# A change to a kernel

A Trainium2 kernel in raw Bass for eight cores. Each change is traced through the code before it is run; then its result is given, and at the end why.

## The inputs

From the reference program:

~~~python
kernel_name = 'mk_adj_preln_d1_adj_r2_3d3795'
_drawn_inputs = setup_inputs
def setup_inputs(seed: int=0):
    np.random.seed(seed)
    _w = jnp.asarray
    def _rec_inputs():
        import jax
        import jax.numpy as jnp
        _gk = jax.random.key(seed)
        x = -1.394e-06 + 0.9999 * jax.random.normal(jax.random.fold_in(_gk, 1), (8192, 256), jnp.float32)
        _a = jax.random.bernoulli(jax.random.fold_in(_gk, 2), 0.000488281, (8192, 8192))
        _a = jnp.logical_or(_a, jnp.swapaxes(_a, -1, -2))
        _a = jnp.logical_or(_a, jnp.eye(8192, dtype=bool))
        adj = _a.astype(jnp.int32)
        return (x, adj)
    x, adj = _rec_inputs()
    def _L0_gnn_setup():
        import jax, jax.numpy as jnp
        import numpy as np
        N = 4096
        IN_F = 256
        OUT_F = 256
        ALPHA = 0.2
        NEG_BIG = -9000000000000000.0
        key = jax.random.key(seed)
        k1, k2, k3, k4 = jax.random.split(key, 4)
        adjacency = jax.random.randint(k1, (N, N), 0, 2, dtype=jnp.int32)
        features = jax.random.normal(k2, (N, IN_F), dtype=jnp.float32)
        W = jax.random.normal(k3, (IN_F, OUT_F), dtype=jnp.float32) * (1.0 / np.sqrt(IN_F))
        attn = jax.random.normal(k4, (2 * OUT_F, 1), dtype=jnp.float32) * 0.05
        return {'adjacency': adjacency, 'features': features, 'W': W, 'attn': attn}
    _L0_gnn_all = _L0_gnn_setup()
    _L0_gnn_in = {k: v for k, v in _L0_gnn_all.items() if k in ('W', 'attn')}
    del _L0_gnn_all
    return {'x': x, 'adj': adj, 'L0_gnn_W': _L0_gnn_in['W'], 'L0_gnn_attn': _L0_gnn_in['attn']}
def setup_inputs(seed=0):
    import zlib
    import numpy as np
    out = dict(_drawn_inputs(seed))
    spreads = {}
    factors = {}
    for name, (base, spread) in spreads.items():
        noise = np.random.default_rng([zlib.crc32(name.encode()), seed]).standard_normal(out[name].shape)
        drawn = base * np.exp(spread * noise) if base else spread * noise
        out[name] = jnp.asarray(drawn.astype(out[name].dtype))
    for name, factor in factors.items():
        out[name] = (out[name] * factor).astype(out[name].dtype)
    return out
~~~

## The kernel

This version passes the check below. Parts that the changes do not touch are left out, as marked.

~~~python
import math
from contextlib import ExitStack
import numpy as np
import concourse.bass as bass
import concourse.mybir as mybir
FP32 = mybir.dt.float32
FP16 = mybir.dt.float16
BF16 = mybir.dt.bfloat16
I32 = mybir.dt.int32
ALU = mybir.AluOpType
ACT = mybir.ActivationFunctionType
AX = mybir.AxisListType
CORES = 8
PART = 128
N, F, O = 8192, 256, 256
ROWS = N // CORES
OWN = ROWS // PART
TILES = N // PART
GROUP = OWN
GROUPS = TILES // GROUP
KC = F // PART
PAIR = 2
PAIRS = TILES // PAIR
SLOPE = 0.2
LN_EPS = 1e-5
MASKED = 9e15
WEIGHT_SCALE = 64.0
VALUE_SCALE = 1024.0
SCORE_MOST = 5.9
SCORE_LEAST = -7.7
RDEN_MOST = 1.0
EDGE = 2.0 ** 96
REST_BITS = 13
X_RING, ADJ_RING, MASK_RING, WORD_RING, VALUE_RING = 2, 4, 6, 8, 3
MASK_LEAD = 4
HELD, HELD_BEFORE, HELD_BEFORE_FIRST = 5, 1, 3
BY_ACT = (2, 5) + (4,) * (GROUPS - 2)
ACT_OUTS = 4
NORM_STEPS = 2
PACK_STEPS = 3
WARM_FIRST, WARM_SECOND, WARM_THIRD = 12, 14, 8
CHUNK = 1024
CHUNKS = N // CHUNK
FOURS = TILES // 4
def build_program(nc):
    x_dram = nc.dram_tensor("x_nodes", [GROUPS, PART, GROUP, F], FP32, kind="ExternalInput").ap()
    adj_dram = nc.dram_tensor("adj_columns", [PAIRS, PART, PAIR, ROWS], I32, kind="ExternalInput").ap()
    adj_row_dram = nc.dram_tensor("adj_rows", [OWN, PART, N], I32, kind="ExternalInput").ap()
    w_dram = nc.dram_tensor("w_rows", [PART, KC, O], FP32, kind="ExternalInput").ap()
    score_dram = nc.dram_tensor("w_columns_attn", [PART, KC * F + 2 * KC], FP32, kind="ExternalInput").ap()
    out_dram = nc.dram_tensor("out_rows", [OWN, PART, O], FP32, kind="ExternalOutput").ap()
    s2_dram = nc.dram_tensor("s2_row", [TILES, PART], FP32, kind="Internal").ap()
    ctx = ExitStack()
    with ctx:
        def sb(name, shape, dt):
            return ctx.enter_context(nc.sbuf_tensor(name, shape, dt))
        def sem(name):
            return ctx.enter_context(nc.semaphore(name))
        ident = sb("ident", [PART, PART], FP32)
        ones = sb("ones", [PART, PART], FP32)
        neg_half = sb("neg_half", [PART, GROUP], FP32)
        ln_weight = sb("ln_weight", [PART, 1], FP32)
        ln_value = sb("ln_value", [PART, 1], FP32)
        w_sb = sb("w_sb", [PART, KC, O], FP32)
        score_sb = sb("score_sb", [PART, KC * F + 2 * KC], FP32)
        wT_sb = score_sb[:, 0:KC * F].rearrange("p (c f) -> p c f", c=KC)
        attn_col = score_sb[:, KC * F:].rearrange("p (c a) -> p c a", c=KC)
        wa_bc = sb("wa_bc", [PART, 2, F], FP32)
        x_own = sb("x_own", [PART, GROUP, F], FP32)
        stats = sb("stats", [PART, TILES, 6], FP32)
        mean_var = sb("mean_var", [PART, TILES, 2], FP32)
# ... lines 72 to 86 left out
        r_high = sb("r_high", [PART, OWN], FP32)
        r_word = sb("r_word", [PART, OWN], FP32)
        r_bc = sb("r_bc", [PART, ROWS], FP32)
        dot_out = sb("dot_out", [PART, GROUP, F], BF16)
        rden = sb("rden", [PART, OWN], FP32)
        mean_rows = sb("mean_rows", [PART, 2, F], FP32)
        mean_T = sb("mean_T", [PART, 2, KC * PART], FP32)
        neg_part = sb("neg_part", [PART, 2, O], FP32)
        exp_part = sb("exp_part", [PART, 2, O], FP32)
        x_plus = sb("x_plus", [PART, 2, O], FP32)
        out_rows = sb("out_rows_sb", [PART, OWN, O], FP32)
        extremes = sb("extremes", [PART, 4], FP32)
        within = sb("within", [PART, 4], FP32)
        all_within = sb("all_within", [PART, 1], FP32)
        over_any = sb("over_any", [PART, 1], I32)
        s2T = sb("s2T", [TILES, PART], FP32)
        shift = sb("shift", [PART, TILES], FP32)
        neg_max = sb("neg_max", [PART, 2], FP32)
        g_den = sb("g_den", [PART, 2], FP32)
        WORDS = {"x": X_RING * GROUP * F, "centred": 2 * GROUP * F, "adj": ADJ_RING * PAIR * ROWS,
                 "mask": MASK_RING * ROWS // 2, "word": WORD_RING * ROWS,
                 "value": VALUE_RING * GROUP * (F + 2)}
        GENERAL = TILES * F + 2 * N + 4 * CHUNK + 2 * 4 * PART
# ... lines 110 to 114 left out
        def part_of(name):
            return arena[:, start[name]:start[name] + WORDS[name]]
# ... lines 117 to 123 left out
        HIGH, REST = 0, 1
# ... lines 125 to 136 left out
        def high_half(words):
            return words.bitcast(FP16).rearrange("p (t two) -> p t two", two=2)[:, :, 1]
        def rest_half(words):
            return words.bitcast(FP16).rearrange("p (t two) -> p t two", two=2)[:, :, 0]
        acc = [ctx.enter_context(nc.psum_tensor(f"acc{t}", [PART, 512], FP32)) for t in range(OWN)]
        ps_r = [acc[0], acc[OWN // 2]]
        ps_wa = [acc[2][:, 0:F], acc[3][:, 0:F]]
        ps_within = acc[0][:, F:F + 1]
        const_ready = sem("const_ready")
        w_loaded = sem("w_loaded")
        attn_loaded = sem("attn_loaded")
        x_first = [sem(f"x_first{i}") for i in range(GROUP // 2)]
        x_loaded = [sem(f"x_loaded{i}") for i in range(X_RING)]
        adj_loaded = [sem(f"adj_loaded{i}") for i in range(ADJ_RING)]
        wa_done = sem("wa_done")
# ... lines 152 to 176 left out
        word_ready = sem("word_ready")
        word_used = sem("word_used")
        row_summed = sem("row_summed")
        rden_ready = sem("rden_ready")
        mean_rows_ready = sem("mean_rows_ready")
        mean_T_done = sem("mean_T_done")
        mean_T_ready = sem("mean_T_ready")
        h_done = sem("h_done")
        neg_ready = sem("neg_ready")
        exp_part_ready = sem("exp_part_ready")
        x_plus_ready = sem("x_plus_ready")
        out_ready = sem("out_ready")
        out_stored = sem("out_stored")
        check_step = sem("check_step")
        within_ready = sem("within_ready")
        within_summed = sem("within_summed")
# ... lines 193 to 212 left out
        g_meanT_ready = sem("g_meanT_ready")
# ... lines 214 to 219 left out
        def x_tile(j):
            return x_own[:, j, :] if j < GROUP else x_ring[:, (j // GROUP - 1) % X_RING, j % GROUP, :]
        def group_of(n):
            return slice(n * GROUP, (n + 1) * GROUP)
        def load_flag(eng):
            eng.wait_ge(over_ready, 1)
            return eng.value_load(over_any[0:1, 0:1], min_val=0, max_val=1)
        def in_general(eng, flag, hinted, general):
            eng.wait_ge(out_stored, 16 * OWN)
            name = f"general_{eng.engine.value}"
            eng.br_eq(flag, 0, on_true=name + "_end", on_false=name).branch_hint(hinted, "LikelyTaken")
            with nc.body(name, valid_engines=[eng.engine]):
                general()
                eng.br(name + "_end")
            nc.switch_bb(name + "_end")
        def act_measured(n):
            return sum(BY_ACT[:n])
        PARTS = ((0, GROUP // 2), (GROUP // 2, GROUP)) + tuple((n * GROUP, (n + 1) * GROUP) for n in range(1, GROUPS))
        PART_STARTS = {first: p for p, (first, _) in enumerate(PARTS)}
        def tiles_of(p):
            return slice(*PARTS[p])
        def last_part(n):
            return n + 1
        def chain_before(n):
            return n * NORM_STEPS + (n + 1 if n else 0) * PACK_STEPS
        def chain_normed(p):
            return p * PACK_STEPS + max(p, 1) * NORM_STEPS
        FIRST_STEPS = (GROUP - BY_ACT[0]) // 2
        VALUES_IN = ((0, 1), (2,), (3,), (4,), (5,), (6,), (7,), ())
        HIGHS_IN = ((0, 1, 2), (3,), (4,), (5,), (6,), (7,), (), ())
        ACT_MEASURED_IN = (((), (3,), (4,), (), (), (), (), ()),) \
            + (((0,), (1,), (2,), (3,), (), (), (), ()),) * (GROUPS - 1)
        MEASURED_IN = (((), (), (5,), (6, 7), (), (), (), ()),) \
            + (((4,), (5,), (6,), (7,), (), (), (), ()),) * (GROUPS - 1)
        OWN_DOTTED_BEFORE, OWN_DOTTED_AT = (4, 5), (6, 7)
        SCORED_AT, PACK_AT = 1, 2
        CENTRED_IN = ((), (), (), (0, 1), (2, 3), (4, 5), (6, 7), ())
        DOTTED_IN = ((), (), (), (), (0, 1), (2, 3), (4, 5), (6, 7))
        block = ctx.enter_context(nc.Block())
        @block.sync
        def _(sync):
            def load_x(n):
                if n - X_RING >= 1:
                    sync.wait_ge(centred_ready, (n - X_RING + 1) * GROUP)
                sync.dma_start(x_ring[:, (n - 1) % X_RING, :, :], x_dram[n]).then_inc(x_loaded[(n - 1) % X_RING], 16)
            def load_adj(m):
                if m >= ADJ_RING:
                    sync.wait_ge(mask_ready, (m - ADJ_RING + 1) * PAIR)
                sync.dma_start(adj_ring[:, m % ADJ_RING, :, :], adj_dram[m]).then_inc(adj_loaded[m % ADJ_RING], 16)
# ... lines 269 to 272 left out
            load_adj(0)
            sync.dma_start(w_sb[:, :, :], w_dram).then_inc(w_loaded, 16)
            per_group = GROUP // PAIR
            for m in range(1, PAIRS):
# ... lines 277 to 281 left out
            for t in range(OWN):
                if t == OWN - 1:
                    flag = load_flag(sync)
                sync.wait_ge(out_ready, t + 1)
                sync.dma_start(out_dram[t], out_rows[:, t, :]).then_inc(out_stored, 16)
            def general():
                for n in range(GROUPS):
                    sync.dma_start(g_feat[:, group_of(n), :], x_dram[n]).then_inc(g_x_loaded, 16)
                sync.wait_ge(g_s2T_ready, 1)
                sync.dma_start(s2_dram, s2T[:, :]).then_inc(g_s2_stored, 16)
                sync.wait_ge(g_s2_stored, 16)
                s2_row = s2_dram.rearrange("(one t) p -> one (t p)", one=1)
                sync.dma_start(g_s2, s2_row.to_broadcast([PART, N])).then_inc(g_s2_loaded, 16)
                for t in range(OWN):
                    for c in range(CHUNKS):
                        n = CHUNKS * t + c
                        if n:
                            sync.wait_ge(g_adj_read, n)
                        sync.dma_start(g_adj, adj_row_dram[t][:, c * CHUNK:(c + 1) * CHUNK]).then_inc(g_adj_loaded, 16)
                    sync.wait_ge(g_out_ready, t + 1)
                    sync.dma_start(out_dram[t], out_rows[:, 0, :]).then_inc(g_out_stored, 16)
                    sync.wait_ge(g_out_stored, 16 * t + 16)
# ... lines 304 to 319 left out
        def _(act):
            def make_mask(j):
                m = j // PAIR
                if j % PAIR == 0:
                    act.wait_ge(adj_loaded[m % ADJ_RING], 16 * (m // ADJ_RING + 1))
                if j >= MASK_RING:
                    act.wait_ge(word_ready, j - MASK_RING + 1)
                nc.scalar.activation(mask[:, j % MASK_RING, :], adj_ring[:, m % ADJ_RING, j % PAIR, :], ACT.Relu,
                                     scale=EDGE).then_inc(mask_ready, 1)
            def mean_by_act(n, k):
                if n == 0:
                    act.wait_ge(x_first[k // 2], 16)
                elif k == 0:
                    act.wait_ge(x_loaded[(n - 1) % X_RING], 16 * ((n - 1) // X_RING + 1))
                j, count = n * GROUP + k, act_measured(n) + k
                if count >= ACT_OUTS:
                    act.wait_ge(act_squares_ready, count - ACT_OUTS + 1)
                nc.scalar.activation(act_out[:, count % ACT_OUTS, :], x_tile(j), ACT.Copy, scale=-1.0 / F,
                                     accum_out=neg_mean[:, j:j + 1]).then_inc(act_mean_ready, 1)
            def squares_by_act(n, k):
                j, count = n * GROUP + k, act_measured(n) + k
                act.wait_ge(act_mean_ready, count + 1)
                nc.scalar.activation(act_out[:, count % ACT_OUTS, :], x_tile(j), ACT.Square, bias=neg_mean[:, j:j + 1],
                                     accum_out=sum_sq[:, j:j + 1]).then_inc(act_squares_ready, 1)
            def centre(n, k):
                if k < BY_ACT[n]:
                    act.wait_ge(act_mean_ready, act_measured(n) + k + 1)
                elif n == 0:
                    act.wait_ge(mean_ready, (k - BY_ACT[0]) // 2 + 1)
                elif k == BY_ACT[n]:
                    act.wait_ge(mean_ready, FIRST_STEPS + n)
                if n >= 2 and k == 0:
                    act.wait_ge(value_ready, (n - 1) * GROUP)
                j = n * GROUP + k
                nc.scalar.activation(centred[:, n % 2, k, :], x_tile(j), ACT.Relu, bias=neg_mean[:, j:j + 1]) \
                    .then_inc(centred_ready, 1)
            def exps(p):
                act.wait_ge(s2_ready, p + 1)
                nc.scalar.activation(u_all[:, tiles_of(p)], s2_all[:, tiles_of(p)], ACT.Exp,
                                     bias=ln_weight[:, 0:1], scale=1.0 - SLOPE).then_inc(exp_ready, 1)
                nc.scalar.activation(d_all[:, tiles_of(p)], s2_all[:, tiles_of(p)], ACT.Exp,
                                     bias=ln_value[:, 0:1], scale=SLOPE).then_inc(exp_ready, 1)
            def value_high(n, k):
                j = n * GROUP + k
                if j in PART_STARTS:
                    act.wait_ge(scale_ready, PART_STARTS[j] + 1)
                if n >= VALUE_RING:
                    act.wait_ge(word_used, j - VALUE_RING * GROUP + 1)
                nc.scalar.activation(values[:, n % VALUE_RING, k, HIGH, 0:F], centred[:, n % 2, k, :], ACT.Copy,
                                     scale=value_scale[:, j:j + 1]).then_inc(high_ready, 1)
            def keep_wa(a):
                act.wait_ge(wa_done, a + 1)
                nc.scalar.activation(wa_bc[:, a, :], ps_wa[a], ACT.Copy).then_inc(wa_ready, 1)
            def keep_r(half):
                rows = slice(half * ROWS // 2, (half + 1) * ROWS // 2)
                act.wait_ge(r_spread, half + 1)
                nc.scalar.activation(r_bc[:, rows], ps_r[half][:, :], ACT.Copy).then_inc(r_ready, 1)
            for k in range(BY_ACT[0]):
                mean_by_act(0, k)
# ... lines 379 to 405 left out
            for g in range(GROUPS):
                n = g + 1
                if g == GROUPS // 2:
                    hinted = act.mark_branch_hint_location()
                for k in range(GROUP):
                    j = g * GROUP + k
                    if g == 0 and k == SCORED_AT:
                        exps(1)
                    if n < GROUPS:
                        for i in ACT_MEASURED_IN[g][k]:
                            mean_by_act(n, i)
                    for i in HIGHS_IN[k]:
                        if g > 0 or k > 0:
                            value_high(g, i)
                    if n < GROUPS:
# ... lines 421 to 426 left out
                    if j + MASK_LEAD < TILES:
                        make_mask(j + MASK_LEAD)
            def mean_of(t):
                act.wait_ge(rden_ready, t + 1)
                if t >= 2:
                    act.wait_ge(mean_T_done, t - 1)
                nc.scalar.activation(mean_rows[:, t % 2, :], acc[t][:, 0:F], ACT.Copy, scale=rden[:, t:t + 1]) \
                    .then_inc(mean_rows_ready, 1)
            def elu_neg(t):
                act.wait_ge(h_done, t + 1)
                if t >= 2:
                    act.wait_ge(out_ready, t - 1)
                nc.scalar.activation(neg_part[:, t % 2, :], acc[t][:, F:F + O], ACT.Relu, scale=-1.0) \
                    .then_inc(neg_ready, 1)
            def elu_exp(t):
                act.wait_ge(neg_ready, t + 1)
                nc.scalar.activation(exp_part[:, t % 2, :], neg_part[:, t % 2, :], ACT.Exp, scale=-1.0) \
                    .then_inc(exp_part_ready, 1)
            for t in range(OWN + 1):
                if t < OWN:
                    mean_of(t)
                if t > 0:
                    elu_neg(t - 1)
                    elu_exp(t - 1)
            flag = load_flag(act)
            def general():
                act.wait_ge(g_x_loaded, 16 * GROUPS)
                act.wait_ge(g_shift_ready, 1)
                for j in range(TILES):
                    last = nc.scalar.activation(g_feat[:, j, :], g_feat[:, j, :], ACT.Relu, bias=shift[:, j:j + 1],
                                                scale=rstd[:, j:j + 1])
                last.then_inc(g_feat_ready, 1)
                for t in range(OWN):
                    act.wait_ge(g_max_ready, t + 1)
                    nc.scalar.activation(g_score, g_score, ACT.Exp, bias=neg_max[:, 1:2], accum_out=g_den[:, 0:1]) \
                        .then_inc(g_w_ready, 1)
                    act.wait_ge(g_h_done, t + 1)
                    nc.scalar.activation(neg_part[:, 0, :], acc[3][:, 0:O], ACT.Relu, scale=-1.0) \
                        .then_inc(g_neg_ready, 1)
                    act.wait_ge(g_neg_ready, t + 1)
                    nc.scalar.activation(exp_part[:, 0, :], neg_part[:, 0, :], ACT.Exp, scale=-1.0) \
                        .then_inc(g_exp_ready, 1)
            in_general(act, flag, hinted, general)
        @block.vector
        def _(dve):
            def measure(n, k):
                j = n * GROUP + k
                if n == 0 and k % 2 == 0:
                    dve.wait_ge(x_first[k // 2], 16)
                if n > 0 and k == BY_ACT[n]:
                    dve.wait_ge(x_loaded[(n - 1) % X_RING], 16 * ((n - 1) // X_RING + 1))
                nc.vector.bn_stats(stats[:, j, :], x_tile(j)).then_inc(stats_done, 1)
            def means(first, end, step):
                groups_begun = (end - 1) // GROUP + 1
                dve.wait_ge(stats_done, end - act_measured(groups_begun))
                for j in range(first, end):
                    last = nc.vector.bn_aggr(mean_var[:, j, :], stats[:, j, :])
                last.then_inc(aggregated, 1)
                dve.wait_ge(aggregated, step + 1)
                nc.vector.tensor_scalar(neg_mean[:, first:end], mean_var[:, first:end, 0], -1.0, None, ALU.mult) \
                    .then_inc(mean_ready, 1)
            def means_of_group(n):
                means(n * GROUP + BY_ACT[n], (n + 1) * GROUP, FIRST_STEPS + n - 1)
# ... lines 490 to 506 left out
            def dot(n, k, a, raw, dotted, place):
                j = n * GROUP + k
                dve.wait_ge(centred_ready, j + 1)
                nc.vector.scalar_tensor_tensor(out=dot_out[:, place, :], in0=centred[:, n % 2, k, :], scalar=1.0,
                                               in1=wa_bc[:, a, :], op0=ALU.mult, op1=ALU.mult,
                                               accum_out=raw[:, j:j + 1]).then_inc(dotted, 1)
            def dot_s2(n, k):
                if n == 0:
                    dve.wait_ge(s1_dotted, k + 1)
                else:
                    dve.wait_ge(s2_dotted, (n - 1) * GROUP + k + 1)
                dot(n, k, 1, raw_s2, s2_dotted, k)
            def finish_s2(p):
                dve.wait_ge(s2_dotted, PARTS[p][1])
                dve.wait_ge(rstd_ready, max(p, 1))
                nc.vector.tensor_tensor(s2_all[:, tiles_of(p)], raw_s2[:, tiles_of(p)], rstd[:, tiles_of(p)],
                                        ALU.mult).then_inc(s2_ready, 1)
            def cut(high, whole):
                return nc.vector.tensor_scalar(high.bitcast(I32), whole.bitcast(I32), REST_BITS, REST_BITS,
                                               ALU.logical_shift_right, ALU.logical_shift_left)
# ... lines 527 to 544 left out
            def value_rest(n, k):
                j = n * GROUP + k
                if j in PART_STARTS:
                    dve.wait_ge(chain_step, chain_normed(PART_STARTS[j]) + PACK_STEPS)
                dve.wait_ge(high_ready, j + 1)
                nc.vector.scalar_tensor_tensor(out=values[:, n % VALUE_RING, k, REST, 0:F],
                                               in0=centred[:, n % 2, k, :], scalar=value_scale[:, j:j + 1],
                                               in1=values[:, n % VALUE_RING, k, HIGH, 0:F],
                                               op0=ALU.mult, op1=ALU.subtract).then_inc(value_ready, 1)
            def weigh(j, rows=slice(0, ROWS), ready=word_ready):
                if j in PART_STARTS:
                    dve.wait_ge(u_word_ready, 2 * PART_STARTS[j] + 2)
                dve.wait_ge(mask_ready, j + 1)
                if j >= WORD_RING:
                    dve.wait_ge(word_used, j - WORD_RING + 1)
                nc.vector.scalar_tensor_tensor(out=word[:, j % WORD_RING, rows], in0=r_bc[:, rows],
                                               scalar=u_word[:, j:j + 1], in1=mask[:, j % MASK_RING, rows],
                                               op0=ALU.max, op1=ALU.min).then_inc(ready, 1)
            def dot_s1(k):
                if k == 0:
                    dve.wait_ge(wa_ready, 1)
                dot(0, k, 0, raw_s1, s1_dotted, k)
            for i in range(FIRST_STEPS):
                first = BY_ACT[0] + 2 * i
                measure(0, first)
# ... lines 570 to 578 left out
            dve.wait_ge(rstd_ready, 1)
            nc.vector.tensor_tensor(s1_own[:, :], raw_s1[:, :], rstd[:, 0:OWN], ALU.mult).then_inc(s1_ready, 1)
            dve.wait_ge(wa_ready, 2)
            dot_s2(0, 0)
# ... lines 583 to 595 left out
            def last_scores(n):
                for i in DOTTED_IN[GROUP - 1]:
                    dot_s2(n, i)
                finish_s2(last_part(n))
            for g in range(GROUPS):
# ... lines 601 to 604 left out
                for k in range(GROUP):
# ... lines 606 to 626 left out
                            pack(1)
                    if more:
                        for i in MEASURED_IN[g][k]:
                            measure(n, i)
                    for i in VALUES_IN[k]:
                        value_rest(g, i)
                    if normed:
                        for i in DOTTED_IN[k]:
                            dot_s2(n, i)
                    if more and k == GROUP - 1:
                        pack(last_part(n))
            def denominator(t):
                dve.wait_ge(row_summed, t + 1)
                nc.vector.reciprocal(rden[:, t:t + 1], acc[t][:, F:F + 1]).then_inc(rden_ready, 1)
            def keep_T(t):
                dve.wait_ge(mean_T_done, t + 1)
                if t >= 2:
                    dve.wait_ge(h_done, t - 1)
                nc.vector.tensor_copy(mean_T[:, t % 2, :], acc[t][:, 0:KC * PART]).then_inc(mean_T_ready, 1)
            def add_x(t):
                dve.wait_ge(neg_ready, t + 1)
                nc.vector.scalar_tensor_tensor(out=x_plus[:, t % 2, :], in0=acc[t][:, F:F + O], scalar=0.0,
                                               in1=x_own[:, t, :], op0=ALU.max, op1=ALU.add).then_inc(x_plus_ready, 1)
            def finish_rows(t):
                dve.wait_ge(x_plus_ready, t + 1)
                dve.wait_ge(exp_part_ready, t + 1)
                nc.vector.scalar_tensor_tensor(out=out_rows[:, t, :], in0=exp_part[:, t % 2, :], scalar=-1.0,
                                               in1=x_plus[:, t % 2, :], op0=ALU.add, op1=ALU.add).then_inc(out_ready, 1)
            def check_scores():
                nc.vector.tensor_reduce(extremes[:, 0:1], s2_all[:, :], op=ALU.max, axis=AX.X).then_inc(check_step, 1)
                nc.vector.tensor_reduce(extremes[:, 1:2], s2_all[:, :], op=ALU.min, axis=AX.X).then_inc(check_step, 1)
                nc.vector.tensor_reduce(extremes[:, 2:3], s1_own[:, :], op=ALU.min, axis=AX.X).then_inc(check_step, 1)
                dve.wait_ge(check_step, 3)
                for i, limit, op in ((0, SCORE_MOST, ALU.is_le), (1, SCORE_LEAST, ALU.is_ge),
                                     (2, -SCORE_MOST, ALU.is_ge)):
                    nc.vector.tensor_scalar(within[:, i:i + 1], extremes[:, i:i + 1], limit, None, op) \
                        .then_inc(check_step, 1)
            def check_rows():
                dve.wait_ge(rden_ready, OWN)
                nc.vector.tensor_reduce(extremes[:, 3:4], rden[:, :], op=ALU.max, axis=AX.X).then_inc(check_step, 1)
                dve.wait_ge(check_step, 7)
                nc.vector.tensor_scalar(within[:, 3:4], extremes[:, 3:4], RDEN_MOST, None, ALU.is_le) \
                    .then_inc(check_step, 1)
                dve.wait_ge(check_step, 8)
                nc.vector.tensor_reduce(all_within[:, :], within[:, :], op=ALU.min, axis=AX.X).then_inc(within_ready, 1)
            dve.wait_ge(s2_ready, len(PARTS))
            check_scores()
            for t in range(OWN):
                if t > 0:
                    keep_T(t - 1)
                if t > 1:
                    finish_rows(t - 2)
                denominator(t)
                if 0 < t < OWN - 1:
                    add_x(t - 1)
            check_rows()
            keep_T(OWN - 1)
            dve.wait_ge(within_summed, 1)
            nc.vector.tensor_scalar(over_any[:, :], ps_within, float(PART), None, ALU.is_lt).then_inc(over_ready, 1)
            add_x(OWN - 2)
            finish_rows(OWN - 2)
            flag = load_flag(dve)
            add_x(OWN - 1)
            finish_rows(OWN - 1)
            def general():
                nc.vector.tensor_tensor(shift[:, :], neg_mean[:, :], rstd[:, :], ALU.mult).then_inc(g_shift_ready, 1)
                dve.wait_ge(g_s2T_done, 1)
                nc.vector.tensor_copy(s2T[:, :], acc[1][0:TILES, 0:PART]).then_inc(g_s2T_ready, 1)
                dve.wait_ge(g_s2_loaded, 16)
                def scores(t, c):
                    n = CHUNKS * t + c
                    columns = slice(c * CHUNK, (c + 1) * CHUNK)
                    dve.wait_ge(g_adj_loaded, 16 * n + 16)
                    if n:
                        dve.wait_ge(g_step, 3 * n)
                    if c == 0 and t > 0:
                        dve.wait_ge(g_summed, FOURS * t)
                    nc.vector.tensor_scalar(g_edge, g_adj, 0.0, 0.5, ALU.is_gt, ALU.subtract).then_inc(g_adj_read, 1)
                    nc.vector.tensor_scalar(g_raw, g_s2[:, columns], s1_own[:, t:t + 1], None, ALU.add) \
                        .then_inc(g_step, 1)
                    dve.wait_ge(g_step, 3 * n + 1)
                    nc.vector.scalar_tensor_tensor(out=g_leaky, in0=g_raw, scalar=SLOPE, in1=g_raw, op0=ALU.mult,
                                                   op1=ALU.max).then_inc(g_step, 1)
                    dve.wait_ge(g_step, 3 * n + 2)
                    dve.wait_ge(g_adj_read, n + 1)
                    nc.vector.scalar_tensor_tensor(out=g_score[:, columns], in0=g_edge, scalar=2 * MASKED, in1=g_leaky,
                                                   op0=ALU.mult, op1=ALU.min).then_inc(g_step, 1)
                for t in range(OWN):
                    for c in range(CHUNKS):
                        scores(t, c)
                    dve.wait_ge(g_step, 3 * CHUNKS * (t + 1))
                    nc.vector.tensor_reduce(neg_max[:, 0:1], g_score, op=ALU.max, axis=AX.X).then_inc(g_top_ready, 1)
                    dve.wait_ge(g_top_ready, t + 1)
                    nc.vector.tensor_scalar(neg_max[:, 1:2], neg_max[:, 0:1], -1.0, None, ALU.mult) \
                        .then_inc(g_max_ready, 1)
                    for q in range(FOURS):
                        dve.wait_ge(g_wT_done, FOURS * t + q + 1)
                        if FOURS * t + q >= 2:
                            dve.wait_ge(g_summed, FOURS * t + q - 1)
                        nc.vector.tensor_copy(g_wT[:, q % 2, :], acc[1 + q % 2][:, :]).then_inc(g_wT_ready, 1)
                    dve.wait_ge(g_w_ready, t + 1)
                    nc.vector.reciprocal(g_den[:, 1:2], g_den[:, 0:1]).then_inc(g_rden_ready, 1)
                    dve.wait_ge(g_rden_ready, t + 1)
                    dve.wait_ge(g_summed, FOURS * (t + 1))
                    nc.vector.tensor_scalar(mean_rows[:, 0, :], acc[0][:, 0:F], g_den[:, 1:2], None, ALU.mult) \
                        .then_inc(g_mean_ready, 1)
                    dve.wait_ge(g_meanT_done, t + 1)
                    nc.vector.tensor_copy(mean_T[:, 0, :], acc[3][:, 0:KC * PART]).then_inc(g_meanT_ready, 1)
                    dve.wait_ge(g_neg_ready, t + 1)
                    nc.vector.scalar_tensor_tensor(out=x_plus[:, 0, :], in0=acc[3][:, 0:O], scalar=0.0,
                                                   in1=x_own[:, t, :], op0=ALU.max, op1=ALU.add).then_inc(g_xp_ready, 1)
                    dve.wait_ge(g_xp_ready, t + 1)
                    dve.wait_ge(g_exp_ready, t + 1)
                    if t > 0:
                        dve.wait_ge(g_out_stored, 16 * t)
                    nc.vector.scalar_tensor_tensor(out=out_rows[:, 0, :], in0=exp_part[:, 0, :], scalar=-1.0,
                                                   in1=x_plus[:, 0, :], op0=ALU.add, op1=ALU.add) \
                        .then_inc(g_out_ready, 1)
            in_general(dve, flag, hinted, general)
        @block.tensor
        def _(pe):
            def keep_clock_up(n):
                for _ in range(n):
                    nc.tensor.matmul(acc[OWN - 1][:, 0:PART], ones[:, :], ones[:, :], start=True, stop=True)
            pe.wait_ge(const_ready, 1)
            keep_clock_up(WARM_FIRST)
            pe.wait_ge(attn_loaded, 16)
            for a in range(2):
                for c in range(KC):
                    last = nc.tensor.matmul(ps_wa[a],
                                            attn_col[:, c, a:a + 1].to_broadcast([PART, PART]), wT_sb[:, c, :],
                                            start=(c == 0), stop=(c == KC - 1))
                last.then_inc(wa_done, 1)
            keep_clock_up(WARM_SECOND)
            pe.wait_ge(const_ready, 6)
            pe.wait_ge(r_word_ready, 2)
            for t in range(OWN):
                last = nc.tensor.transpose(ps_r[t // 4][:, t % 4 * PART:(t % 4 + 1) * PART],
                                           r_word[:, t:t + 1].to_broadcast([PART, PART]), ident[:, :])
                if t % 4 == 3:
                    last.then_inc(r_spread, 1)
            keep_clock_up(WARM_THIRD)
            def add(j, t, of=("high", "rest")):
                n, k = j // GROUP, j % GROUP
                rows = slice(t * PART, (t + 1) * PART)
# ... lines 772 to 782 left out
            for j in range(TILES - HELD):
                if j == TILES // 2:
                    hinted = pe.mark_branch_hint_location()
                if j == 0:
                    pe.wait_ge(first_half_ready, 1)
                    pe.wait_ge(high_ready, 1)
                    pe.wait_ge(chain_step, NORM_STEPS + PACK_STEPS)
                    for t in range(OWN):
                        if t == OWN // 2:
                            pe.wait_ge(word_ready, 1)
                        add(j, t, ("high",))
                else:
                    pe.wait_ge(word_ready, j + 1)
                pe.wait_ge(value_ready, j + 1)
                for t in range(OWN):
                    last = add(j, t, ("rest",) if j == 0 else ("high", "rest"))
                last.then_inc(word_used, 1)
            def transpose_means(t):
                pe.wait_ge(mean_rows_ready, t + 1)
                for c in range(KC):
                    last = nc.tensor.transpose(acc[t][:, c * PART:(c + 1) * PART],
                                               mean_rows[:, t % 2, c * PART:(c + 1) * PART], ident[:, :])
                last.then_inc(mean_T_done, 1)
            def apply_w(t):
                if t == 0:
                    pe.wait_ge(w_loaded, 16)
                pe.wait_ge(mean_T_ready, t + 1)
                for c in range(KC):
                    last = nc.tensor.matmul(acc[t][:, F:F + O], mean_T[:, t % 2, c * PART:(c + 1) * PART],
                                            w_sb[:, c, :], start=(c == 0), stop=(c == KC - 1))
                last.then_inc(h_done, 1)
            def add_held(t, first, end):
                for j in range(TILES - HELD + first, TILES - HELD + end):
                    if t == 0:
                        pe.wait_ge(word_ready, j + 1)
                        pe.wait_ge(value_ready, j + 1)
                    last = add(j, t)
                if end == HELD:
                    last.then_inc(row_summed, 1)
            add_held(0, 0, HELD)
            for t in range(1, OWN):
                before = HELD_BEFORE_FIRST if t == 1 else HELD_BEFORE
                add_held(t, 0, before)
                transpose_means(t - 1)
                add_held(t, before, HELD)
                apply_w(t - 1)
            transpose_means(OWN - 1)
            pe.wait_ge(out_ready, 1)
            pe.wait_ge(within_ready, 1)
            nc.tensor.matmul(ps_within, ones[:, :], all_within[:, :], start=True, stop=True).then_inc(within_summed, 1)
            apply_w(OWN - 1)
            flag = load_flag(pe)
            def general():
                nc.tensor.transpose(acc[1][0:TILES, 0:PART], s2_all[:, :], ident[:, :]).then_inc(g_s2T_done, 1)
                pe.wait_ge(g_s2T_ready, 1)
                pe.wait_ge(g_feat_ready, 1)
                def transpose_w(t, q):
                    if FOURS * t + q >= 2:
                        pe.wait_ge(g_wT_ready, FOURS * t + q - 1)
                    for j in range(4):
                        at = (4 * q + j) * PART
                        last = nc.tensor.transpose(acc[1 + q % 2][:, j * PART:(j + 1) * PART], g_score[:, at:at + PART],
                                                   ident[:, :])
                    last.then_inc(g_wT_done, 1)
                for t in range(OWN):
                    pe.wait_ge(g_w_ready, t + 1)
                    if t > 0:
                        pe.wait_ge(g_mean_ready, t)
                    transpose_w(t, 0)
                    for q in range(FOURS):
                        if q + 1 < FOURS:
                            transpose_w(t, q + 1)
                        pe.wait_ge(g_wT_ready, FOURS * t + q + 1)
                        for j in range(4):
                            node = 4 * q + j
                            last = nc.tensor.matmul(acc[0][:, 0:F], g_wT[:, q % 2, j * PART:(j + 1) * PART],
                                                    g_feat[:, node, :], start=(node == 0), stop=(node == TILES - 1))
                        last.then_inc(g_summed, 1)
                    pe.wait_ge(g_mean_ready, t + 1)
                    if t > 0:
                        pe.wait_ge(g_out_ready, t)
                    for c in range(KC):
                        last = nc.tensor.transpose(acc[3][:, c * PART:(c + 1) * PART],
                                                   mean_rows[:, 0, c * PART:(c + 1) * PART], ident[:, :])
                    last.then_inc(g_meanT_done, 1)
                    pe.wait_ge(g_meanT_ready, t + 1)
                    for c in range(KC):
                        last = nc.tensor.matmul(acc[3][:, 0:O], mean_T[:, 0, c * PART:(c + 1) * PART], w_sb[:, c, :],
                                                start=(c == 0), stop=(c == KC - 1))
                    last.then_inc(g_h_done, 1)
            in_general(pe, flag, hinted, general)
def kernel(x, adj, L0_gnn_W, L0_gnn_attn):
    import concourse.bacc as bacc
    from concourse.bass_utils import run_bass_kernel_spmd
# ... lines 877 to 898 left out
~~~

## The check

Each version is built for the chip and then run in the instruction-level simulator with its race detector on. The run must end, and the outputs must be finite and agree with the reference within bounds. A version can fail by a data race, a semaphore race, a deadlock, NaN or inf, wrong values, a read of memory that it has not written, or a refusal by the build. The simulator fills memory that was never written with NaN and refuses most reads of bytes that still belong to an earlier tile.

## Change 1, to the kernel above

~~~diff
--- before.py
+++ after.py
@@ -29,11 +29,15 @@
 SCORE_MOST = 5.9
 SCORE_LEAST = -7.7
 RDEN_MOST = 1.0
+W_SCALE = 2.0
+W_SQUARES_MOST, W_SQUARES_LEAST = 2.0 ** 28, 0.5
 EDGE = 2.0 ** 96
 REST_BITS = 13
 X_RING, ADJ_RING, MASK_RING, WORD_RING, VALUE_RING = 2, 4, 6, 8, 3
 MASK_LEAD = 4
 HELD, HELD_BEFORE, HELD_BEFORE_FIRST = 5, 1, 3
+W_LAG = 2
+W_HIGH_IN, W_REST_IN = 4, 5
 BY_ACT = (2, 5) + (4,) * (GROUPS - 2)
 ACT_OUTS = 4
 NORM_STEPS = 2
@@ -62,6 +66,8 @@
         ln_weight = sb("ln_weight", [PART, 1], FP32)
         ln_value = sb("ln_value", [PART, 1], FP32)
         w_sb = sb("w_sb", [PART, KC, O], FP32)
+        w_high = sb("w_high", [PART, KC, O], FP16)
+        w_rest = sb("w_rest", [PART, KC, O], FP16)
         score_sb = sb("score_sb", [PART, KC * F + 2 * KC], FP32)
         wT_sb = score_sb[:, 0:KC * F].rearrange("p (c f) -> p c f", c=KC)
         attn_col = score_sb[:, KC * F:].rearrange("p (c a) -> p c a", c=KC)
@@ -90,13 +96,15 @@
         dot_out = sb("dot_out", [PART, GROUP, F], BF16)
         rden = sb("rden", [PART, OWN], FP32)
         mean_rows = sb("mean_rows", [PART, 2, F], FP32)
-        mean_T = sb("mean_T", [PART, 2, KC * PART], FP32)
+        mean_T = sb("mean_T", [PART, KC * PART], FP32)
+        mean_high = sb("mean_high", [PART, 2, KC * PART], FP16)
+        mean_rest = sb("mean_rest", [PART, 2, KC * PART], FP16)
         neg_part = sb("neg_part", [PART, 2, O], FP32)
         exp_part = sb("exp_part", [PART, 2, O], FP32)
         x_plus = sb("x_plus", [PART, 2, O], FP32)
         out_rows = sb("out_rows_sb", [PART, OWN, O], FP32)
-        extremes = sb("extremes", [PART, 4], FP32)
-        within = sb("within", [PART, 4], FP32)
+        extremes = sb("extremes", [PART, 5], FP32)
+        within = sb("within", [PART, 6], FP32)
         all_within = sb("all_within", [PART, 1], FP32)
         over_any = sb("over_any", [PART, 1], I32)
         s2T = sb("s2T", [TILES, PART], FP32)
@@ -142,6 +150,7 @@
         ps_r = [acc[0], acc[OWN // 2]]
         ps_wa = [acc[2][:, 0:F], acc[3][:, 0:F]]
         ps_within = acc[0][:, F:F + 1]
+        ps_h = [acc[t][:, F:F + O] for t in range(OWN - 1)] + [acc[1][:, 0:O]]
         const_ready = sem("const_ready")
         w_loaded = sem("w_loaded")
         attn_loaded = sem("attn_loaded")
@@ -180,7 +189,11 @@
         rden_ready = sem("rden_ready")
         mean_rows_ready = sem("mean_rows_ready")
         mean_T_done = sem("mean_T_done")
-        mean_T_ready = sem("mean_T_ready")
+        mean_high_ready = sem("mean_high_ready")
+        mean_rest_ready = sem("mean_rest_ready")
+        w_high_ready = sem("w_high_ready")
+        w_squared = sem("w_squared")
+        w_rest_ready = sem("w_rest_ready")
         h_done = sem("h_done")
         neg_ready = sem("neg_ready")
         exp_part_ready = sem("exp_part_ready")
@@ -411,6 +424,10 @@
                     j = g * GROUP + k
                     if g == 0 and k == SCORED_AT:
                         exps(1)
+                    if g == W_HIGH_IN and k == GROUP - 1:
+                        act.wait_ge(w_loaded, 16)
+                        nc.scalar.activation(w_high[:, :, :], w_sb[:, :, :], ACT.Copy, scale=W_SCALE) \
+                            .then_inc(w_high_ready, 1)
                     if n < GROUPS:
                         for i in ACT_MEASURED_IN[g][k]:
                             mean_by_act(n, i)
@@ -432,22 +449,34 @@
                     act.wait_ge(mean_T_done, t - 1)
                 nc.scalar.activation(mean_rows[:, t % 2, :], acc[t][:, 0:F], ACT.Copy, scale=rden[:, t:t + 1]) \
                     .then_inc(mean_rows_ready, 1)
+            def keep_high(t):
+                act.wait_ge(mean_T_done, t + 1)
+                if t >= 2:
+                    act.wait_ge(h_done, t - 1)
+                nc.scalar.activation(mean_high[:, t % 2, :], acc[t][:, 0:KC * PART], ACT.Copy, scale=1.0 / W_SCALE) \
+                    .then_inc(mean_high_ready, 1)
             def elu_neg(t):
                 act.wait_ge(h_done, t + 1)
                 if t >= 2:
                     act.wait_ge(out_ready, t - 1)
-                nc.scalar.activation(neg_part[:, t % 2, :], acc[t][:, F:F + O], ACT.Relu, scale=-1.0) \
+                nc.scalar.activation(neg_part[:, t % 2, :], ps_h[t], ACT.Relu, scale=-1.0) \
                     .then_inc(neg_ready, 1)
             def elu_exp(t):
                 act.wait_ge(neg_ready, t + 1)
                 nc.scalar.activation(exp_part[:, t % 2, :], neg_part[:, t % 2, :], ACT.Exp, scale=-1.0) \
                     .then_inc(exp_part_ready, 1)
-            for t in range(OWN + 1):
-                if t < OWN:
-                    mean_of(t)
+            for t in range(OWN):
                 if t > 0:
-                    elu_neg(t - 1)
-                    elu_exp(t - 1)
+                    keep_high(t - 1)
+                mean_of(t)
+                if t >= W_LAG:
+                    elu_neg(t - W_LAG)
+                    if t == OWN - 1:
+                        keep_high(t)
+                    elu_exp(t - W_LAG)
+            for t in range(OWN - W_LAG, OWN):
+                elu_neg(t)
+                elu_exp(t)
             flag = load_flag(act)
             def general():
                 act.wait_ge(g_x_loaded, 16 * GROUPS)
@@ -560,6 +589,17 @@
                 nc.vector.scalar_tensor_tensor(out=word[:, j % WORD_RING, rows], in0=r_bc[:, rows],
                                                scalar=u_word[:, j:j + 1], in1=mask[:, j % MASK_RING, rows],
                                                op0=ALU.max, op1=ALU.min).then_inc(ready, 1)
+            def square_w():
+                dve.wait_ge(w_loaded, 16)
+                nc.vector.scalar_tensor_tensor(out=w_rest[:, :, :], in0=w_sb[:, :, :], scalar=1.0, in1=w_sb[:, :, :],
+                                               op0=ALU.mult, op1=ALU.mult,
+                                               accum_out=extremes[:, 4:5]).then_inc(w_squared, 1)
+            def rest_of_w():
+                dve.wait_ge(w_squared, 1)
+                dve.wait_ge(w_high_ready, 1)
+                nc.vector.scalar_tensor_tensor(out=w_rest[:, :, :], in0=w_sb[:, :, :], scalar=W_SCALE,
+                                               in1=w_high[:, :, :], op0=ALU.mult,
+                                               op1=ALU.subtract).then_inc(w_rest_ready, 1)
             def dot_s1(k):
                 if k == 0:
                     dve.wait_ge(wa_ready, 1)
@@ -630,6 +670,10 @@
                             measure(n, i)
                     for i in VALUES_IN[k]:
                         value_rest(g, i)
+                    if g == W_REST_IN and k == 0:
+                        square_w()
+                    if g == W_REST_IN and k == 1:
+                        rest_of_w()
                     if normed:
                         for i in DOTTED_IN[k]:
                             dot_s2(n, i)
@@ -638,14 +682,16 @@
             def denominator(t):
                 dve.wait_ge(row_summed, t + 1)
                 nc.vector.reciprocal(rden[:, t:t + 1], acc[t][:, F:F + 1]).then_inc(rden_ready, 1)
-            def keep_T(t):
-                dve.wait_ge(mean_T_done, t + 1)
+            def keep_rest(t):
+                dve.wait_ge(mean_high_ready, t + 1)
                 if t >= 2:
                     dve.wait_ge(h_done, t - 1)
-                nc.vector.tensor_copy(mean_T[:, t % 2, :], acc[t][:, 0:KC * PART]).then_inc(mean_T_ready, 1)
+                nc.vector.scalar_tensor_tensor(out=mean_rest[:, t % 2, :], in0=acc[t][:, 0:KC * PART],
+                                               scalar=1.0 / W_SCALE, in1=mean_high[:, t % 2, :], op0=ALU.mult,
+                                               op1=ALU.subtract).then_inc(mean_rest_ready, 1)
             def add_x(t):
                 dve.wait_ge(neg_ready, t + 1)
-                nc.vector.scalar_tensor_tensor(out=x_plus[:, t % 2, :], in0=acc[t][:, F:F + O], scalar=0.0,
+                nc.vector.scalar_tensor_tensor(out=x_plus[:, t % 2, :], in0=ps_h[t], scalar=0.0,
                                                in1=x_own[:, t, :], op0=ALU.max, op1=ALU.add).then_inc(x_plus_ready, 1)
             def finish_rows(t):
                 dve.wait_ge(x_plus_ready, t + 1)
@@ -657,30 +703,33 @@
                 nc.vector.tensor_reduce(extremes[:, 1:2], s2_all[:, :], op=ALU.min, axis=AX.X).then_inc(check_step, 1)
                 nc.vector.tensor_reduce(extremes[:, 2:3], s1_own[:, :], op=ALU.min, axis=AX.X).then_inc(check_step, 1)
                 dve.wait_ge(check_step, 3)
-                for i, limit, op in ((0, SCORE_MOST, ALU.is_le), (1, SCORE_LEAST, ALU.is_ge),
-                                     (2, -SCORE_MOST, ALU.is_ge)):
-                    nc.vector.tensor_scalar(within[:, i:i + 1], extremes[:, i:i + 1], limit, None, op) \
+                dve.wait_ge(w_squared, 1)
+                for i, of, limit, op in ((0, 0, SCORE_MOST, ALU.is_le), (1, 1, SCORE_LEAST, ALU.is_ge),
+                                         (2, 2, -SCORE_MOST, ALU.is_ge), (4, 4, W_SQUARES_MOST, ALU.is_le),
+                                         (5, 4, W_SQUARES_LEAST, ALU.is_ge)):
+                    nc.vector.tensor_scalar(within[:, i:i + 1], extremes[:, of:of + 1], limit, None, op) \
                         .then_inc(check_step, 1)
             def check_rows():
                 dve.wait_ge(rden_ready, OWN)
                 nc.vector.tensor_reduce(extremes[:, 3:4], rden[:, :], op=ALU.max, axis=AX.X).then_inc(check_step, 1)
-                dve.wait_ge(check_step, 7)
+                dve.wait_ge(check_step, 9)
                 nc.vector.tensor_scalar(within[:, 3:4], extremes[:, 3:4], RDEN_MOST, None, ALU.is_le) \
                     .then_inc(check_step, 1)
-                dve.wait_ge(check_step, 8)
+                dve.wait_ge(check_step, 10)
                 nc.vector.tensor_reduce(all_within[:, :], within[:, :], op=ALU.min, axis=AX.X).then_inc(within_ready, 1)
             dve.wait_ge(s2_ready, len(PARTS))
             check_scores()
             for t in range(OWN):
                 if t > 0:
-                    keep_T(t - 1)
-                if t > 1:
-                    finish_rows(t - 2)
+                    keep_rest(t - 1)
                 denominator(t)
-                if 0 < t < OWN - 1:
-                    add_x(t - 1)
-            check_rows()
-            keep_T(OWN - 1)
+                if t == OWN - 1:
+                    check_rows()
+                if t >= W_LAG:
+                    add_x(t - W_LAG)
+                    if t == OWN - 1:
+                        keep_rest(t)
+                    finish_rows(t - W_LAG)
             dve.wait_ge(within_summed, 1)
             nc.vector.tensor_scalar(over_any[:, :], ps_within, float(PART), None, ALU.is_lt).then_inc(over_ready, 1)
             add_x(OWN - 2)
@@ -731,7 +780,7 @@
                     nc.vector.tensor_scalar(mean_rows[:, 0, :], acc[0][:, 0:F], g_den[:, 1:2], None, ALU.mult) \
                         .then_inc(g_mean_ready, 1)
                     dve.wait_ge(g_meanT_done, t + 1)
-                    nc.vector.tensor_copy(mean_T[:, 0, :], acc[3][:, 0:KC * PART]).then_inc(g_meanT_ready, 1)
+                    nc.vector.tensor_copy(mean_T[:, :], acc[3][:, 0:KC * PART]).then_inc(g_meanT_ready, 1)
                     dve.wait_ge(g_neg_ready, t + 1)
                     nc.vector.scalar_tensor_tensor(out=x_plus[:, 0, :], in0=acc[3][:, 0:O], scalar=0.0,
                                                    in1=x_own[:, t, :], op0=ALU.max, op1=ALU.add).then_inc(g_xp_ready, 1)
@@ -805,11 +854,18 @@
                 last.then_inc(mean_T_done, 1)
             def apply_w(t):
                 if t == 0:
-                    pe.wait_ge(w_loaded, 16)
-                pe.wait_ge(mean_T_ready, t + 1)
+                    pe.wait_ge(w_rest_ready, 1)
+                pe.wait_ge(mean_high_ready, t + 1)
                 for c in range(KC):
-                    last = nc.tensor.matmul(acc[t][:, F:F + O], mean_T[:, t % 2, c * PART:(c + 1) * PART],
-                                            w_sb[:, c, :], start=(c == 0), stop=(c == KC - 1))
+                    nc.tensor.matmul(ps_h[t], mean_high[:, t % 2, c * PART:(c + 1) * PART], w_rest[:, c, :],
+                                     start=(c == 0), stop=False)
+                for c in range(KC):
+                    nc.tensor.matmul(ps_h[t], mean_high[:, t % 2, c * PART:(c + 1) * PART], w_high[:, c, :],
+                                     start=False, stop=False)
+                pe.wait_ge(mean_rest_ready, t + 1)
+                for c in range(KC):
+                    last = nc.tensor.matmul(ps_h[t], mean_rest[:, t % 2, c * PART:(c + 1) * PART], w_high[:, c, :],
+                                            start=False, stop=(c == KC - 1))
                 last.then_inc(h_done, 1)
             def add_held(t, first, end):
                 for j in range(TILES - HELD + first, TILES - HELD + end):
@@ -821,13 +877,15 @@
                     last.then_inc(row_summed, 1)
             add_held(0, 0, HELD)
             for t in range(1, OWN):
-                before = HELD_BEFORE_FIRST if t == 1 else HELD_BEFORE
+                before = HELD_BEFORE_FIRST if t <= W_LAG else HELD_BEFORE
                 add_held(t, 0, before)
                 transpose_means(t - 1)
                 add_held(t, before, HELD)
-                apply_w(t - 1)
+                if t >= W_LAG:
+                    apply_w(t - W_LAG)
             transpose_means(OWN - 1)
-            pe.wait_ge(out_ready, 1)
+            apply_w(OWN - 2)
+            pe.wait_ge(out_ready, 2)
             pe.wait_ge(within_ready, 1)
             nc.tensor.matmul(ps_within, ones[:, :], all_within[:, :], start=True, stop=True).then_inc(within_summed, 1)
             apply_w(OWN - 1)
@@ -867,7 +925,7 @@
                     last.then_inc(g_meanT_done, 1)
                     pe.wait_ge(g_meanT_ready, t + 1)
                     for c in range(KC):
-                        last = nc.tensor.matmul(acc[3][:, 0:O], mean_T[:, 0, c * PART:(c + 1) * PART], w_sb[:, c, :],
+                        last = nc.tensor.matmul(acc[3][:, 0:O], mean_T[:, c * PART:(c + 1) * PART], w_sb[:, c, :],
                                                 start=(c == 0), stop=(c == KC - 1))
                     last.then_inc(g_h_done, 1)
             in_general(pe, flag, hinted, general)
~~~

### Trace

1. Hunks in order.
 - Constants W_SCALE 2, the square limits 2^28 and 0.5, W_LAG 2, W_HIGH_IN 4, W_REST_IN 5.
 - New fp16 `w_high`, `w_rest`. `mean_T` loses its slot dimension. New two-slot fp16 `mean_high`, `mean_rest`. `extremes` has 5 columns, `within` 6.
 - `ps_h`: acc[t][:, 256:512] for t=0..6 and acc[1][:, 0:256] for t=7.
 - `mean_T_ready` is replaced by high and rest semaphores; `w_high_ready`, `w_squared` and `w_rest_ready` are added.
 - ACT: writes `w_high` in g=4, k=7; `keep_high`; the tail is reordered with lag 2.
 - DVE: `square_w` and `rest_of_w` in g=5; `keep_rest`; five limit checks; the tail is reordered.
 - PE: six fp16 matmuls per `apply_w`, lag 2, `out_ready` wait 2. The general path uses the 2-D `mean_T`.

2. Space. Growth is 2048 (w halves) − 1024 (`mean_T`) + 2048 (mean halves) + 12 = 3084 bytes. The arena holds max(33840, 37888) words if sized by GENERAL, 151552 bytes. The printed tensors outside it add about 45 KB, giving about 196.5 KB before growth against about 212,800. The total cannot be formed because lines 72 to 86 are left out. Those appear to be mostly per-tile columns of 256 bytes plus `act_out`, so an overflow is not shown.

3. Who writes `w_high` and `w_rest` before PE reads them? ACT waits `w_loaded` 16 and writes `w_high`. DVE `square_w` waits `w_loaded`, writes `w_rest` as scratch and accumulates into extremes[:, 4:5]. `rest_of_w` waits `w_squared` 1 and `w_high_ready` 1, then overwrites `w_rest`. PE waits `w_rest_ready` 1, which also covers `w_high` and, for the general path, `w_sb`. The write-after-write on `w_rest` is closed by `dve.wait_ge(w_squared, 1)`.

4. Can the wait on `w_high_ready` stall the main loop? ACT at g=4, k=7 (j=39) has earlier mask waits up to make_mask(42), needing `word_ready` 35. Its `value_high` and group-5 measuring and centring need DVE work of g=4 at most, as far as printed. DVE waits at g=5, k=1. The pipeline code at lines 421 to 426 and 606 to 626 is left out; nothing printed makes ACT need DVE past that wait.

5. Legality. `keep_rest` takes one PSUM input and one SBUF fp16 input and writes SBUF fp16. All operands start at partition 0, so the two-quadrant hazard does not arise. The matmuls are fp16 × fp16 into fp32 PSUM. `square_w` has an fp16 output with an fp32 accumulator, a narrow element output beside an fp32 sum. The Trainium skill's VectorE page computes in FP32 internally.

6. PSUM suspicion: `apply_w(t)` starts after only `mean_high_ready` t+1, then writes acc[t][:, 256:512]. `keep_rest(t)`, released by that same semaphore, reads acc[t][:, 0:256], the same bank. The Trainium skill (PSUM) states that a different address in the same bank × quadrant still collides. Does anything else order them?
 - t=0: `apply_w(0)` runs in PE trip 2, after `transpose_means(1)`, which waits `mean_rows_ready` 2. `mean_of(1)` waits `rden_ready` 2. `denominator(1)` is queued on DVE directly after `keep_rest(0)`.
 - t=3: PE trip 5, after `transpose_means(4)`, `mean_rows_ready` 5, `rden_ready` 5; DVE trip 4 is `keep_rest(3)`, then `denominator(4)`.
 - t=5: PE trip 7, behind `denominator(6)`, which follows `keep_rest(5)`.
 - t=6: after `transpose_means(7)`, hence `denominator(7)`, which follows `keep_rest(6)`.
 The VectorE page says the next op does not start until the pipe empties, and the PSUM page that the queue is strict FIFO, so the increment of `denominator` covers the PSUM read before it. The suspicion closes with `dve.wait_ge(row_summed, t + 1)` and its reciprocal placed after `keep_rest(t - 1)`.

7. t=7 has no later denominator. `apply_w(7)` writes acc[1][:, 0:256], while `keep_rest(7)` reads acc[7]: different banks. Readers of acc[1] are keep_high(1), keep_rest(1), elu_neg(1) and add_x(1). `pe.wait_ge(out_ready, 2)` needs finish_rows(1), after `x_plus_ready` 2 and `neg_ready` 2. Closed. `ps_within` in acc[0] follows the same wait, and rows 0 are finished. DVE reads it after `within_summed` while PE is in acc[1].

8. Accumulation. In `apply_w` the first matmul starts the bank; five more add to it, the last with stop. No other start lands in that bank between them. Clearing bits leaves the data in columns 0:256 intact. The add_held groups are in acc[t], interleaved with transposes in acc[t−1] only.

9. Slots. `keep_high(t)` waits `h_done` t−1, meaning apply_w(t−2) finished; that also required mean_rest t−2, so DVE's read of mean_high slot t%2 is over. `keep_rest(t)` waits the same count. `mean_rows` slot: mean_of(t) waits `mean_T_done` t−1. `neg_part` and `exp_part`: elu_neg(t) waits `out_ready` t−1, which is finish_rows(t−2). `x_plus`: add_x(7) waits `neg_ready` 8, and elu_neg(7) waited `out_ready` 6, which is finish_rows(5).

10. Deadlock by hand.
 - Trip 2: ACT keep_high(1), mean_of(2), elu_neg(0) waiting `h_done` 1. PE trip 2 does transpose(1), row_summed 3, apply_w(0). DVE has done keep_rest(0), denominator(1). It proceeds.
 - Trip 3: keep_high(2) needs `mean_T_done` 3 (PE trip 3) and `h_done` 1. PE's transpose(2) needs mean_of(2), which precedes elu_neg(0). It proceeds.
 - Trip 5: DVE denominator(5) follows finish_rows(2), needing `h_done` 3 from PE trip 4. Present.
 - Trip 7: mean_of(7) needs row_summed 8 and elu_neg(4), `h_done` 5 from PE trip 6. Then PE transpose(7) and apply_w(6). ACT elu_neg(5) has `h_done` 6; keep_high(7) needs `mean_T_done` 8 and `h_done` 6. DVE check_rows, add_x(5), keep_rest(7), finish_rows(5).
 - End: PE's `within_ready` comes from check_rows, before add_x(5). apply_w(7) gets high 8 and rest 8. elu_neg(6) needs `out_ready` 5 and elu_neg(7) needs 6; both precede DVE's wait on `within_summed`. No cycle.

11. `check_step`: 3 reductions, 5 limits make 8, the rden reduction 9, the scalar 10. Waits 3, 9, 10 agree. `within` columns 0,1,2,4,5 and 3 are all written before the reduction. Column 4 of `extremes` is covered by `w_squared`. Each new semaphore has one incrementing engine.

12. Values. Per partition, 512 weights of variance 1/256 give a square sum near 2 with deviation 0.125, inside 0.5 to 2^28, so these limits do not raise the flag. Scaling is 2 × 1/2 = 1. Halves 2w ≈ 0.125 leave rests up to about 2^-14, some subnormal in fp16 with step 2^-24; the omitted rest × rest term is smaller than the kept terms by about 2^-22. The error is near fp32 level. The Trainium skill does not say whether fp16 subnormals are kept on PE; flushing would cost about 1e-4 relative at most.

13. General path: one `mean_T` slot is written by DVE after `g_meanT_done` t+1, which PE raises after the previous trip's matmuls. SP, ACT, DVE and PE enter after `out_stored` 128, past the last read of acc[1].

14. No fault was found. The riskiest access is the first matmul of `apply_w(t)` into the bank `keep_rest(t)` reads, closed by the lag through `pe.wait_ge(mean_rows_ready, t + 1)` and `rden_ready`. Remaining doubt is the unseen space total and how the detector credits same-engine order. The forecast is a pass.

Verdict before the run: it passes the check (chance of passing: 86 in 100).

### Result

The version passed the check. It also gave the right result on a Trainium2 chip.

## Why change 1 passed

A near version deadlocked:

~~~text
DeadlockException: Deadlock detected!
simulate(): machine quiescent with 7 timeline(s) still parked — deadlock:
  The program has branches, so an instruction said to be still to come may never run.
  Core 0: ACT is stuck at I-979 (Activation, kernel.py:466): neg_ready (Sem151) is 7 and must be >= 8. Everything found on this core that adds to it has run; ACT I-977 (Activation, kernel.py:462) is the last in program order.
  Core 0: SP is stuck at I-144 (DMACopy, kernel.py:299): out_ready (Sem154) is 6 and must be >= 7. DVE I-2010 (TensorScalarPtr, kernel.py:699) would add 1, but DVE is stuck at it; 1 more instruction would add to it.
[cut]
~~~

From that version to this one:

~~~diff
--- before.py
+++ after.py
@@ -475,5 +475,5 @@
                         keep_high(t)
                     elu_exp(t - W_LAG)
-            for t in range(OWN - W_LAG + 1, OWN):
+            for t in range(OWN - W_LAG, OWN):
                 elu_neg(t)
                 elu_exp(t)
~~~

The place most easily broken is the end of the lag-2 tail. The ACT loop `for t in range(OWN)` runs `elu_neg(t - W_LAG)` from t=2 to t=7, which covers rows 0 to 5. `for t in range(OWN - W_LAG, OWN)` must therefore supply rows 6 and 7. The rule comes from the code: every count waited for must be produced.

The near version's `range(OWN - W_LAG + 1, OWN)` gives only row 7.
- `neg_ready` goes from 6 to 7 by `elu_neg(7)`, and `elu_exp(7)` waits for 8. This is the message's ACT line.
- DVE passes `add_x(6)`, which waits for 7. `finish_rows(6)` needs `exp_part_ready` 7 and only six exist. It is I-2010: the message says I-2010 would add to `out_ready`, which on DVE only `finish_rows` does, and six have run.
- `out_ready` stays at 6 and SP waits for 7.

The other risk is `apply_w(t)` writing the bank that `keep_rest(t)` reads. For t up to 6, PE first passes `transpose_means(t + 1)`, which needs `mean_of(t + 1)` and so `denominator(t + 1)`, queued on DVE after `keep_rest(t)`. Row 7 goes to `acc[1][:, 0:O]` after `pe.wait_ge(out_ready, 2)`. Moving this lag was not run.

The trace in hindsight. The forecast was right; steps 6, 7 and 10 decide it.

Step 4, "needing `word_ready` 35": `make_mask(42)` waits 42 − 6 + 1 = 37, still within g=4.

Step 12, "about 1e-4 relative at most": a rest up to 2^-14 on 0.125 is 2^-11, about 4.9e-4.

Step 7, "Readers of acc[1] are": `denominator(1)` and `mean_of(1)` read it too, both earlier.

Step 6 cites the pipe emptying, but that page says an unheld next op starts earlier. Steps 2 and 4 rested on left-out lines. The result settles the space and stall doubts, and the chip result shows the arithmetic good enough there; whether subnormals are kept stays open.

To carry over. When a tail loop is given a lag, list the rows done in the loop and in the epilogue and check that each row appears once. Then check that each early write to a PSUM bank still follows the other engine's last read of it.
